# A change to a kernel

A Trainium2 kernel in raw Bass. Each change is traced through the code before it is run; then its result is given, and at the end why.

## The inputs

From the reference program:

~~~python
kernel_name = 'mk_metaformer_d2_conv_nhwc256_r4_c0e1d2'
~~~

The reference program's inputs, by name, type and shape:

~~~text
x: float32 [32, 16, 16, 64]
L0_conv_w1: float32 [3, 3, 64, 64]
L0_conv_b1: float32 [64]
L0_conv_w2: float32 [3, 3, 64, 64]
L0_conv_b2: float32 [64]
L0_ffn_router_w: float32 [8, 64]
L0_ffn_w1: float32 [8, 64, 64]
L0_ffn_b1: float32 [8, 64]
L0_ffn_w2: float32 [8, 64, 64]
L0_ffn_b2: float32 [8, 64]
L1_conv_Wd: float32 [8, 64, 64]
L1_conv_Wc: float32 [64, 512]
L1_conv_bc: float32 [64]
L1_ffn_Wr: float32 [64, 8]
L1_ffn_br: float32 [8]
L1_ffn_W1: float32 [8, 64, 64]
L1_ffn_b1: float32 [8, 64]
L1_ffn_g1: float32 [8, 64]
L1_ffn_be1: float32 [8, 64]
L1_ffn_m1: float32 [8, 64]
L1_ffn_v1: float32 [8, 64]
L1_ffn_W2: float32 [8, 64, 64]
L1_ffn_b2: float32 [8, 64]
L1_ffn_g2: float32 [8, 64]
L1_ffn_be2: float32 [8, 64]
L1_ffn_m2: float32 [8, 64]
L1_ffn_v2: float32 [8, 64]
L1_ffn_Wo: float32 [8, 64, 64]
L1_ffn_bo: float32 [8, 64]
~~~

## The kernel

This version passes the check below. Parts that the changes do not touch are left out, as marked.

~~~python
from contextlib import ExitStack
import concourse.bass as bass
from concourse import mybir
ALU = mybir.AluOpType
ACT = mybir.ActivationFunctionType
AX = mybir.AxisListType
F32 = mybir.dt.float32
F32R = mybir.dt.float32r
P = 128
B, H, W, C = 32, 16, 16, 64
E = 8
T = 4
NP = B // 2
KP = E // 2
CH = P * T
NB = NP // 2
T2 = 2 * T
NG = 4
GP = NP // NG
M = H * W
PADH, PADW = H + 2, W + 2
EPS_C, EPS_T, EPS_BN = 1e-6, 1e-5, 1e-3
ROUNDS = 3
DIRECTIONS = [(0, -1), (1, -1), (1, 0), (1, 1), (0, 1), (-1, 1), (-1, 0), (-1, -1)]
VECS = ["L1_ffn_b1", "L1_ffn_g1", "L1_ffn_be1", "L1_ffn_m1", "L1_ffn_v1",
        "L1_ffn_b2", "L1_ffn_g2", "L1_ffn_be2", "L1_ffn_m2", "L1_ffn_v2"]
ROW = {name: KP * n for n, name in enumerate(VECS)}
ROW_GB1 = KP * len(VECS)
ROW_GB2 = ROW_GB1 + 1
ROW_BC = ROW_GB1 + 2
ROW_ROUTER = ROW_GB1 + 4
ROW_B1 = ROW_ROUTER + E
NROWS = ROW_B1 + E
def wait(eng, sem, value):
    if isinstance(value, int) and value <= 0:
        return
    eng.wait_ge(sem, value)
def rep(ap, axis, n):
    shape = list(ap.shape)
    shape[axis] = n
    return ap.broadcast_to(shape)
def metaformer_kernel(nc, a, out):
    ctx = ExitStack()
    with ctx:
        def sb(name, shape, dt=F32):
            return ctx.enter_context(nc.sbuf_tensor(name, shape, dt))
        sems = {}
        def sem(name):
            sems[name] = ctx.enter_context(nc.semaphore(name))
            return sems[name]
        pair = [ctx.enter_context(nc.psum_tensor(f"pair{i}", [P, 2, 512], F32)) for i in range(4)]
# ... lines 52 to 126 left out
        cw = sb("cw", [P, T2 * E])
        cT = sb("cT", [T2 * E, 2, P])
        c_dram = nc.dram_tensor("c_dram", [NB, 2, E, CH], F32)
        xp = sb("xp", [P, 2, PADH, 2, PADW])
        cvs = sb("cvs", [P, 2, 2, 2, P])
        ln_sum = sb("ln_sum", [P, 2, 2, T2])
        ln_var = sb("ln_var", [P, 2, 2, T2])
        ln_rstd = sb("ln_rstd", [P, 2, 2, T2])
        ln_c = sb("ln_c", [P, 2, 2, T2, C])
        ln_x = sb("ln_x", [P, 2, 2, T2, C])
        xT_flat = xT[:, :, :, :].rearrange("p g c n -> p (g c n)")
        ln_sq = [xT_flat[:, T2 * (C + 1) * st:T2 * (C + 1) * (st + 1)].rearrange("p (t c) -> p t c", c=C + 1) for st in range(2)]
        fsum = sb("fsum", [P, T2, C])
        feat = xT_flat[:, 10 * P:12 * P].rearrange("p (j n) -> p j n", n=C)
        featT = xT_flat[0:C, 12 * P:16 * P]
        fl = sb("fl", [P, 4, T, E])
        fm = sb("fm", [P, 4, T])
        whl = sb("whl", [P, T, 2, E], F32R)
        wT = sb("wT", [2 * E, T * P], F32R)
        wspread = ln_x[:, :, :, :, :].rearrange("p s v t c -> p (s v) (t c)").rearrange("p k (u t n) -> p k u t n", u=2, t=T)
        b2sel = sb("b2sel", [P, KP, 2, E])
        u16 = sb("u16", [2 * E, C])
        ctab = sb("ctab", [P, T * C])
        S = sem
        x_in = [S(f"x_in{g}") for g in range(NG)]
        x_first = [S(f"x_first{half}") for half in range(2)]
        w_gate, w_moe, w_conv, w_ffn, w_vec = S("w_gate"), S("w_moe"), S("w_conv"), S("w_ffn"), S("w_vec")
        consts, consts_v, zeroed = S("consts"), S("consts_v"), S("zeroed")
        vecs_ready, cols_ready = S("vecs_ready"), S("cols_ready")
        neg_shift_dup = S("neg_shift_dup")
        w_hi, router_ready, f2_scaled, b2_sel = (S(n) for n in ("w_hi", "router_ready", "f2_scaled", "b2_sel"))
        own_zero = S("own_zero")
        bn_step, bn_pow, s2_spread = S("bn_step"), S("bn_pow"), S("s2_spread")
        conv_wT, conv_wTs, conv_v, conv_vs = S("conv_wT"), S("conv_wTs"), S("conv_v"), S("conv_vs")
        tok_slot_stats = S("tok_slot_stats")
        tok_mean_var = S("tok_mean_var")
        tok_quarter_var = S("tok_quarter_var")
        tok_half_std = S("tok_half_std")
        tok_inv_std = S("tok_inv_std")
        tok_var_over = S("tok_var_over")
        tok_twice_std = S("tok_twice_std")
        tok_rstd_ready = S("tok_rstd_ready")
        tok_bias_ready = S("tok_bias_ready")
        tok_share_1 = S("tok_share_1")
        tok_share = S("tok_share")
        tok_normed_scalar = S("tok_normed_scalar")
        tok_centred_pool = S("tok_centred_pool")
        tok_normed_pool = S("tok_normed_pool")
        rows_T = S("rows_T")
        rows_T_copied = S("rows_T_copied")
        trace_done = S("trace_done")
        trace_ready = S("trace_ready")
        rtrace_ready = S("rtrace_ready")
        trace_scaled = S("trace_scaled")
        root_trace = S("root_trace")
        gram_done = S("gram_done")
        A_ready = S("A_ready")
        ones_set = S("ones_set")
        ns_square = [S(f"ns_square{g}") for g in range(NG)]
        ns_q = [S(f"ns_q{g}") for g in range(NG)]
        ns_cube = [S(f"ns_cube{g}") for g in range(NG)]
        ns_p = [S(f"ns_p{g}") for g in range(NG)]
        third_vec = S("third_vec")
        third_applied = S("third_applied")
        fourth_vec = S("fourth_vec")
        y_terms = S("y_terms")
        y_ready = S("y_ready")
        conv1_done = S("conv1_done")
        conv1_relu = S("conv1_relu")
        conv2_done = S("conv2_done")
        conv2_tanh = S("conv2_tanh")
        gate_rows_ready = S("gate_rows_ready")
        gate_in_psum = S("gate_in_psum")
        gate_ready = S("gate_ready")
        first_x1 = S("first_x1")
        gated = S("gated")
        x1_ready = S("x1_ready")
        moe_slot_stats = S("moe_slot_stats")
        moe_mean_var = S("moe_mean_var")
        moe_var_eps = S("moe_var_eps")
        moe_rstd_ready = S("moe_rstd_ready")
        moe_centred = S("moe_centred")
        moe_normed = S("moe_normed")
        moe_residual = S("moe_residual")
        tok_T = S("tok_T")
        tok_T_copied = S("tok_T_copied")
        logits_done = S("logits_done")
        route_step = S("route_step")
        route_tanh = S("route_tanh")
        c_T = S("c_T")
        bias_in = S("bias_in")
        c_copied = S("c_copied")
        c_written = S("c_written")
        c_spread = [S(f"c_spread{k}") for k in range(KP)]
        hidden_done = S("hidden_done")
        hidden_gelu = S("hidden_gelu")
        hidden_scaled = S("hidden_scaled")
        second_done = S("second_done")
        moe_y_copied = S("moe_y_copied")
        moe_y_back = S("moe_y_back")
        moe_added = S("moe_added")
        ln_summed = [S(f"ln_summed{st}") for st in range(2)]
        ln_centred = [S(f"ln_centred{st}") for st in range(2)]
        ln_squared = [S(f"ln_squared{st}") for st in range(2)]
        ln_var_ready = [S(f"ln_var_ready{st}") for st in range(2)]
        ln_rstd_ready = [S(f"ln_rstd_ready{st}") for st in range(2)]
        ln_normed = [S(f"ln_normed{st}") for st in range(2)]
        ln_last_normed, ln_eps = S("ln_last_normed"), S("ln_eps")
        mix_T = S("mix_T")
        mix_padded = S("mix_padded")
        conv_done = S("conv_done")
        conv_copied = S("conv_copied")
        mix_back_done = S("mix_back_done")
        mix_added = S("mix_added")
        ffn_T = S("ffn_T")
        ffn_T_copied = S("ffn_T_copied")
        batch_sum = S("batch_sum")
        rt_tensor = S("rt_tensor")
        rt_logits = S("rt_logits")
        rt_vector = S("rt_vector")
        rt_scalar = S("rt_scalar")
        rt_exp_table = S("rt_exp_table")
        rt_spread = S("rt_spread")
        rt_copied_vector = S("rt_copied_vector")
        rt_copied_scalar = S("rt_copied_scalar")
        const_added = S("const_added")
        layer1_done = S("layer1_done")
        layer1_relu = S("layer1_relu")
        layer2_done = S("layer2_done")
        layer2_scaled = S("layer2_scaled")
        layer3_done = S("layer3_done")
        ffn_y_copied = S("ffn_y_copied")
        ffn_y_back = S("ffn_y_back")
        ffn_added = S("ffn_added")
        stored = S("stored")
        x_dram = a["x"].rearrange("b h w c -> (b h w c)").rearrange("(i p n) -> p i n", p=P, n=T * C)
        o_dram = out.rearrange("b h w c -> (b h w c)").rearrange("(i p n) -> p i n", p=P, n=T * C)
        def blk(t, b):
            return t[:, bass.ds(2 * b, 2), :].rearrange("p i (t c) -> p (i t) c", c=C)
        COL_TRACE, COL_THIRD, COL_FOURTH, COL_C1, COL_C2 = 272, 288, 292, 296, 300
        SCALAR_SLOTS = 10
        THIRD = [2.25 ** k / 3.0 for k in range(ROUNDS + 2)]
        def halves(j):
            return slice(C * j, C * (j + 1))
        def group(g):
            return slice(GP * g, GP * (g + 1))
        def state(g, n):
            return bank[g][:, 0:GP * (C + 1)].rearrange("p (i c) -> p i c", c=C + 1)[:, :, 0:n]
        block = ctx.enter_context(nc.Block())
        @block.sync
        def _(sp):
            for half in range(2):
                first = slice(GP // 2 * half, GP // 2 * (half + 1))
                sp.dma_start(x[:, first, :], x_dram[:, first, :]).then_inc(x_first[half], 16)
            for g in range(1, NG):
                sp.dma_start(x[:, GP * g:GP * (g + 1), :], x_dram[:, GP * g:GP * (g + 1), :]).then_inc(x_in[g], 16)
            sp.wait_ge(zeroed, 2)
            for name in VECS:
                sp.dma_start(vec_rows[ROW[name]:ROW[name] + KP, :],
                             a[name].rearrange("(k two) h -> k (two h)", two=2)).then_inc(w_vec, 16)
            for half in range(2):
                s = slice(C * half, C * (half + 1))
                sp.dma_start(vec_rows[ROW_GB1:ROW_GB1 + 1, s], a["L0_conv_b1"].rearrange("(a c) -> a c", a=1)).then_inc(w_vec, 16)
                sp.dma_start(vec_rows[ROW_GB2:ROW_GB2 + 1, s], a["L0_conv_b2"].rearrange("(a c) -> a c", a=1)).then_inc(w_vec, 16)
                sp.dma_start(vec_rows[ROW_ROUTER:ROW_B1, s], a["L0_ffn_router_w"]).then_inc(w_vec, 16)
                sp.dma_start(vec_rows[ROW_B1:NROWS, s], a["L0_ffn_b1"]).then_inc(w_vec, 16)
                sp.dma_start(vec_rows[ROW_BC:ROW_BC + 1, s], a["L1_conv_bc"].rearrange("(a c) -> a c", a=1)).then_inc(w_vec, 16)
            for half in range(2):
                s = slice(C * half, C * (half + 1))
                sp.dma_start(wd[s, :, :], a["L1_conv_Wd"].rearrange("(k two) c e -> two c k e", two=2)[half]).then_inc(w_conv, 16)
            sp.dma_start(wc[:, :, :], a["L1_conv_Wc"].rearrange("o (d e) -> o d e", d=8)).then_inc(w_conv, 16)
            for half in range(2):
                s = slice(C * half, C * (half + 1))
                sp.dma_start(gw1[s, :], a["L0_conv_w1"][1, 1]).then_inc(w_gate, 16)
                sp.dma_start(gw2[s, :], a["L0_conv_w2"][1, 1]).then_inc(w_gate, 16)
            for half in range(2):
                s = slice(C * half, C * (half + 1))
                sp.dma_start(w1f[s, :].rearrange("p (e h) -> p e h", e=E), a["L0_ffn_w1"].rearrange("e c h -> c e h")).then_inc(w_moe, 16)
                sp.dma_start(w2[s, :, :], a["L0_ffn_w2"].rearrange("e h c -> h e c")).then_inc(w_moe, 16)
            for th in range(2):
                for it in range(T):
                    first = T * E * th + it
                    sp.dma_start(b2m[first:first + T * (E - 1) + 1:T, T * th + it, :], a["L0_ffn_b2"]).then_inc(w_moe, 16)
            for half in range(2):
                s = slice(C * half, C * (half + 1))
                sp.dma_start(f1f[s, :].rearrange("p (e h) -> p e h", e=E), a["L1_ffn_W1"].rearrange("e c h -> c e h")).then_inc(w_ffn, 16)
                sp.dma_start(f2[s, :, :], a["L1_ffn_W2"].rearrange("(k two) h o -> two h k o", two=2)[half]).then_inc(w_ffn, 16)
                sp.dma_start(fo[s, :, :], a["L1_ffn_Wo"].rearrange("(k two) h c -> two h k c", two=2)[half]).then_inc(w_ffn, 16)
                sp.dma_start(fo2[s, :, :], a["L1_ffn_Wo"].rearrange("e h c -> h e c")).then_inc(w_ffn, 16)
            for part in range(2):
                sp.dma_start(bo[E * part:E * (part + 1), :], a["L1_ffn_bo"]).then_inc(w_ffn, 16)
            sp.dma_start(wr[:, :], a["L1_ffn_Wr"]).then_inc(w_ffn, 16)
            sp.dma_start(br[:, :], rep(a["L1_ffn_br"].rearrange("(a e) -> a e", a=1), 0, P)).then_inc(w_ffn, 16)
            for b in range(NB):
                sp.wait_ge(c_copied, b + 1)
                sp.dma_start(c_dram.ap()[b].rearrange("h e (r n) -> (h e r) n", r=T), cT[:, b % 2, :]).then_inc(c_written, 16)
                sp.wait_ge(c_written, 16 * (b + 1))
                for k in range(KP):
                    wait(sp, hidden_scaled, KP * (b - 2) + k + 1)
                    wait(sp, c_spread[k], 32 * b)
                    for th in range(2):
                        sp.dma_start(spread[b % 2][halves(th), 2 * k:2 * k + 2, :, :].rearrange("p e i n -> p (e i n)"),
                                     rep(c_dram.ap()[b, th, 2 * k:2 * k + 2].rearrange("(a e) n -> a (e n)", a=1), 0, C)).then_inc(c_spread[k], 16)
            for b in range(NB):
                sp.wait_ge(ffn_added, b + 1)
                sp.dma_start(o_dram[:, 2 * b:2 * b + 2, :], x[:, 2 * b:2 * b + 2, :]).then_inc(stored, 16)
            sp.wait_ge(stored, 16 * NB)
        R_U16, R_FEAT, R_FEATT, R_LOG, R_MAX, R_SUB, R_SUM, R_REC, R_W, R_WH, R_WL, R_CTAB = range(1, 13)
        W_GATE, W_VEC, W_MOE, W_CONV, W_FFN = 64, 16 * (len(VECS) + 10), 16 * 12, 48, 16 * 12
        def pair_of(product, n):
            if product == "layer1":
                at = 2 * n - 1 + max(0, (n - 3) // 4) if n else 0
            elif product == "layer2":
                at = 2 * n + 2 + max(0, (n - 2) // 4)
            else:
                at = 9 * n + 13
            return pair[(3, 1, 0)[at % 3]]
        @block.gpsimd
        def _(pool):
            g = nc.gpsimd
            g.memset(neg_half[:, :], -0.5).then_inc(consts, 1)
            g.memset(pos_half[:, :], 0.5).then_inc(consts, 1)
            g.memset(vec_rows[:, :], 0.0).then_inc(zeroed, 1)
            g.memset(b2m[:, :, :], 0.0).then_inc(zeroed, 1)
            g.memset(ident[:, :], 0.0).then_inc(consts, 1)
            g.memset(half_ident[:, :], 0.0).then_inc(consts, 1)
            g.memset(half_mean[:, :], 0.0).then_inc(consts, 1)
            g.memset(sel_f[:, :, :], 0.0).then_inc(consts, 1)
            g.memset(same_img[:, :], 0.0).then_inc(consts, 1)
            for e in range(E):
                g.memset(rank[:, :].rearrange("p (h e r) -> p h e r", h=2, e=E)[:, :, e, :], float(E - e)).then_inc(consts, 1)
            pool.wait_ge(consts, 15)
            g.memset(same_img[0:C, 0:C], 1.0).then_inc(consts, 1)
            pool.wait_ge(consts, 16)
            g.memset(same_img[C:P, C:P], 1.0).then_inc(consts, 1)
            pool.wait_ge(consts, 17)
            def fill(tile, value, base, pattern):
                return g.affine_select(out=tile, in_=tile, compare_op=ALU.not_equal, fill=value, base=base,
                                       pattern=pattern, channel_multiplier=1)
            fill(ident[:, :], 1.0, 0, [[-1, P]]).then_inc(consts, 1)
            n = 18
            for tile, value, step in ((half_ident, 0.5, (0, -C)), (half_mean, 1.0 / B, (0, -C, C))):
                for base in step:
                    pool.wait_ge(consts, n)
                    fill(tile[:, :], value, base, [[-1, tile.shape[1]]]).then_inc(consts, 1)
                    n += 1
            for base in (0, -E):
                pool.wait_ge(consts, n)
                fill(sel_f[:, :, :].rearrange("p k (u h) -> p k u h", u=2), 1.0, base, [[-2, KP], [-1, 2], [0, C]]).then_inc(consts, 1)
                n += 1
            pool.wait_ge(zeroed, 2)
            def tok_norm_pool(gr):
                slots = slice(SCALAR_SLOTS, 16)
                rows = x[:, group(gr), :].rearrange("p i (t c) -> p (i t) c", c=C)[:, slots, :]
                normed = xn[:, group(gr), :].rearrange("p i (t c) -> p (i t) c", c=C)[:, slots, :]
                over = lambda col: rep(col.rearrange("p (n o) -> p n o", o=1), 2, C)
                pool.wait_ge(tok_mean_var, gr + 1)
                g.tensor_tensor(normed, rows, over(mv2[:, gr % 2, slots, 0]), ALU.subtract).then_inc(tok_centred_pool, 1)
                pool.wait_ge(tok_centred_pool, gr + 1)
                pool.wait_ge(tok_rstd_ready, gr + 1)
                g.tensor_tensor(normed, normed, over(tok_rstd[:, gr % 2, slots]), ALU.mult).then_inc(tok_normed_pool, 1)
            def root_of_trace(gr):
                pool.wait_ge(trace_scaled, gr + 1)
                g.tensor_tensor(root[:, group(gr)], trm[:, group(gr)], pos_half[:, 0:GP], ALU.pow).then_inc(root_trace, 1)
            tok_norm_pool(0)
            tok_norm_pool(1)
            root_of_trace(0)
            tok_norm_pool(2)
            root_of_trace(1)
            tok_norm_pool(3)
            g.memset(xp[:, :, :, :, :], 0.0).then_inc(consts_v, 1)
            g.memset(router[:, :, :], 0.0).then_inc(consts_v, 1)
            g.memset(fsum[:, :, :], 0.0).then_inc(consts_v, 1)
            pool.wait_ge(consts_v, 3)
            root_of_trace(2)
            root_of_trace(3)
            pool.wait_ge(cols_ready, 1)
            col = lambda name: cols[:, ROW[name]:ROW[name] + KP]
            for i, n in enumerate("12"):
                g.tensor_scalar(bn_t[:, 2 * i, :], col("L1_ffn_v" + n), EPS_BN, None, ALU.add).then_inc(bn_step, 1)
            for i in range(2):
                pool.wait_ge(bn_step, i + 1)
                g.tensor_tensor(bn_t[:, 2 * i + 1, :], bn_t[:, 2 * i, :], neg_half[:, 0:KP], ALU.pow).then_inc(bn_pow, 1)
            for i, (n, bn) in enumerate((("1", bn1), ("2", bn2))):
                pool.wait_ge(bn_pow, i + 1)
                k = 2 + 4 * i
                g.tensor_tensor(bn[:, 0, :], bn_t[:, 2 * i + 1, :], col("L1_ffn_g" + n), ALU.mult).then_inc(bn_step, 1)
                g.tensor_tensor(bn_t[:, 2 * i, :], col("L1_ffn_b" + n), col("L1_ffn_m" + n), ALU.subtract).then_inc(bn_step, 1)
                pool.wait_ge(bn_step, k + 2)
# ... lines 416 to 438 left out
            def moe_sub(b):
                if b >= NB:
                    return
                pool.wait_ge(moe_normed, b)
                g.tensor_tensor(xc[:, :, :], blk(x, b), rep(mv[:, 0:T2, 0].rearrange("p (n o) -> p n o", o=1), 2, C),
                                ALU.subtract).then_inc(moe_centred, 1)
# ... lines 445 to 453 left out
            def moe_resid(b):
                if b >= NB:
                    return
                pool.wait_ge(moe_normed, b + 1)
                xb = blk(x, b).rearrange("p (i t) c -> p t i c", i=2)
                g.tensor_tensor(xb, xb, xnb[:, b % 2].rearrange("p (t i) c -> p t i c", i=2), ALU.add).then_inc(moe_residual, 1)
# ... lines 460 to 480 left out
            def ln_scale(st, b):
                pool.wait_ge(ln_var_ready[st], b + 1)
                wait(pool, ln_normed[st], b - 1)
                g.tensor_tensor(ln_rstd[:, st, b % 2, :], ln_var[:, st, b % 2, :], neg_half[:, 0:T2], ALU.pow).then_inc(ln_rstd_ready[st], 1)
# ... lines 485 to 510 left out
        def _(dve):
            v = nc.vector
            def over(col, n, c=C):
                return rep(col.rearrange("p (n o) -> p n o", o=1), 2, c)
# ... lines 515 to 569 left out
            def normal(gr):
                dve.wait_ge(rtrace_ready, gr + 1)
                dve.wait_ge(gram_done, gr + 1)
                v.tensor_tensor(Pm[:, group(gr), 0:C], state(gr, C), over(rtrace[:, group(gr)], GP), ALU.mult).then_inc(A_ready, 1)
            def take_q(gr, k):
                n = C + 1 if k % 2 else C
                dve.wait_ge(ns_square[gr], k + 1)
                v.scalar_tensor_tensor(out=Qm[:, group(gr), 0:n], in0=state(gr, n), scalar=-THIRD[k], in1=Pm[:, group(gr), 0:n],
                                       op0=ALU.mult, op1=ALU.add).then_inc(ns_q[gr], 1)
                if k == 0:
                    v.tensor_copy(Qm[:, group(gr), C:C + 1], state(gr, C + 1)[:, :, C:C + 1]).then_inc(ns_q[gr], 1)
            def take_p(gr, k):
                n = C if k % 2 else C + 1
                dve.wait_ge(ns_cube[gr], k + 1)
                v.scalar_tensor_tensor(out=Pm[:, group(gr), 0:n], in0=state(gr, n), scalar=-THIRD[k], in1=Qm[:, group(gr), 0:n],
                                       op0=ALU.mult, op1=ALU.add).then_inc(ns_p[gr], 1)
            def apply_third(gr):
                gs = group(gr)
                dve.wait_ge(third_vec, gr + 1)
                v.scalar_tensor_tensor(out=cvec[:, gs], in0=bank[gr][:, COL_THIRD:COL_THIRD + GP], scalar=-THIRD[ROUNDS], in1=Qm[:, gs, C],
                                       op0=ALU.mult, op1=ALU.add).then_inc(third_applied, 1)
# ... lines 591 to 598 left out
            def gate_rows(gr):
                gs = group(gr)
                dve.wait_ge(conv2_tanh, gr + 1)
                v.scalar_tensor_tensor(out=gspread[:, gs, :], in0=over(g2[:, gs], GP), scalar=1.0,
                                       in1=rep(half_ident[:, :].rearrange("p (o c) -> p o c", o=1), 1, GP),
                                       op0=ALU.add, op1=ALU.mult).then_inc(gate_rows_ready, 1)
            def moe_stat(b, t):
                if b >= NB:
                    return
                if t == 0:
                    wait(dve, x1_ready, b)
                    wait(dve, moe_mean_var, b)
                v.bn_stats(stats[:, t, :], blk(x, b)[:, t, :]).then_inc(moe_slot_stats, 1)
            def moe_aggr(b):
                dve.wait_ge(moe_slot_stats, T2 * (b + 1))
                wait(dve, moe_var_eps, b)
                wait(dve, moe_centred, b)
                for t in range(T2):
                    last = v.bn_aggr(mv[:, t, :], stats[:, t, :])
                last.then_inc(moe_mean_var, 1)
            def moe_stats(b):
                for t in range(T2):
                    moe_stat(b, t)
                moe_aggr(b)
            def moe_sub(b):
                dve.wait_ge(moe_mean_var, b + 1)
                wait(dve, moe_normed, b)
                v.tensor_tensor(xc[:, :, :], blk(x, b), over(mv[:, 0:T2, 0], T2), ALU.subtract).then_inc(moe_centred, 1)
# ... lines 627 to 634 left out
            ROUTE = 16
            def route(b, part, ahead=NB):
                base = ROUTE * b
                lg = bank[7][:, 0:T2 * E]
                mx = lambda i: m12[:, i, :]
                by_e = lambda flat: flat.rearrange("p (h e r) -> p h r e", h=2, e=E)
                bc = lambda col: rep(col.rearrange("p (h r o) -> p h r o", h=2, o=1), 3, E)
                TT = v.tensor_tensor
                def step(n, after):
                    dve.wait_ge(route_step, base + after)
                if part == 0:
                    dve.wait_ge(logits_done, b + 1)
                    v.tensor_reduce(mx(0), by_e(lg), AX.X, ALU.max).then_inc(route_step, 1)
                    moe_stat(ahead, 0)
                    step(2, 1)
                    TT(by_e(raw1), by_e(lg), bc(mx(0)), ALU.is_equal).then_inc(route_step, 1)
                    moe_stat(ahead, 1)
                    step(3, 2)
                    TT(raw1, raw1, rank[:, :], ALU.mult).then_inc(route_step, 1)
                    moe_stat(ahead, 2)
                    step(4, 3)
                    v.tensor_reduce(mx(2), by_e(raw1), AX.X, ALU.max).then_inc(route_step, 1)
                    moe_stat(ahead, 3)
                    step(5, 4)
                    TT(by_e(one1[:, :]), by_e(raw1), bc(mx(2)), ALU.is_equal).then_inc(route_step, 1)
                    moe_stat(ahead, 4)
                    step(6, 5)
                    v.scalar_tensor_tensor(out=tmp, in0=one1[:, :], scalar=-3.0e38, in1=lg, op0=ALU.mult, op1=ALU.add).then_inc(route_step, 1)
                    moe_stat(ahead, 5)
                    step(7, 6)
                    v.tensor_reduce(mx(1), by_e(tmp), AX.X, ALU.max).then_inc(route_step, 1)
                    step(8, 7)
                    wait(dve, route_tanh, b)
                    TT(mx(4), mx(1), mx(0), ALU.subtract).then_inc(route_step, 1)
                    TT(by_e(one2), by_e(tmp), bc(mx(1)), ALU.is_equal).then_inc(route_step, 1)
                if part == 1:
                    step(10, 9)
                    TT(one2, one2, rank[:, :], ALU.mult).then_inc(route_step, 1)
                    moe_stat(ahead, 6)
                    step(11, 10)
                    v.tensor_reduce(mx(3), by_e(one2), AX.X, ALU.max).then_inc(route_step, 1)
                    moe_stat(ahead, 7)
                    step(12, 11)
                    TT(by_e(one2), by_e(one2), bc(mx(3)), ALU.is_equal).then_inc(route_step, 1)
                    step(13, 12)
                    TT(diff, one2, one1[:, :], ALU.subtract).then_inc(route_step, 1)
                    TT(both[:, :], one1[:, :], one2, ALU.add).then_inc(route_step, 1)
                if part == 2:
                    dve.wait_ge(route_tanh, b + 1)
                    step(15, 14)
                    TT(by_e(diff), by_e(diff), bc(mx(5)), ALU.mult).then_inc(route_step, 1)
                    step(16, 15)
                    wait(dve, c_T, b)
                    TT(cw[:, :], diff, both[:, :], ALU.add).then_inc(route_step, 1)
            def moe_add(b):
                dve.wait_ge(moe_y_back, b + 1)
                dve.wait_ge(moe_residual, b + 1)
                xb = x[:, 2 * b:2 * b + 2, :].rearrange("p i n -> p (i n)")
                v.tensor_tensor(xb, xb, bank[7 if b == NB - 1 else 6], ALU.add).then_inc(moe_added, 1)
            def moe_scale(b, k):
                N = KP * b + k
                dve.wait_ge(c_spread[k], 32 * (b + 1))
                dve.wait_ge(hidden_gelu, 2 * N + 2)
                wait(dve, second_done, N - 1)
                v.tensor_tensor(scaled[:, N % 2].rearrange("p u i n -> p i u n"),
                                pair[N % 2][:, :, :].rearrange("p i (u n) -> p i u n", u=2),
                                spread[b % 2][:, 2 * k:2 * k + 2, :, :].rearrange("p u i n -> p i u n"), ALU.mult).then_inc(hidden_scaled, 1)
            def ln_start(st, b):
                if st:
                    dve.wait_ge(mix_added, b + 1)
                else:
                    dve.wait_ge(moe_added, b + 1)
                v.tensor_reduce(ln_sum[:, st, b % 2, :], blk(x, b), AX.X, ALU.add).then_inc(ln_summed[st], 1)
                dve.wait_ge(ln_summed[st], b + 1)
                wait(dve, ln_squared[st], b - 1)
                wait(dve, ln_normed[st], b - 1)
                v.scalar_tensor_tensor(out=ln_c[:, st, b % 2], in0=over(ln_sum[:, st, b % 2, :], T2), scalar=-1.0 / C, in1=blk(x, b),
                                       op0=ALU.mult, op1=ALU.add).then_inc(ln_centred[st], 1)
            def ln_vars(st, b):
                dve.wait_ge(ln_squared[st], b + 1)
                dve.wait_ge(ln_eps, st + 1)
                wait(dve, ln_rstd_ready[st], b - 1)
                v.tensor_reduce(ln_var[:, st, b % 2, :], ln_sq[st], AX.X, ALU.add).then_inc(ln_var_ready[st], 1)
            def ln_mult(st, b):
                dve.wait_ge(ln_rstd_ready[st], b + 1)
                wait(dve, ffn_T if st else mix_T, b - 1)
                xc_ = ln_c[:, st, b % 2].rearrange("p (i t) c -> p t i c", i=2)
                rs_ = rep(ln_rstd[:, st, b % 2, :].rearrange("p (i t o) -> p t i o", i=2, o=1), 3, C)
                v.tensor_tensor(ln_x[:, st, b % 2].rearrange("p (t i) c -> p t i c", i=2), xc_, rs_,
                                ALU.mult).then_inc(ln_last_normed if st else ln_normed[0], 1)
            def mix_add(b):
                dve.wait_ge(mix_back_done, b + 1)
                xb = x[:, 2 * b:2 * b + 2, :].rearrange("p i n -> p (i n)")
                v.tensor_tensor(xb, xb, bank[7], ALU.add).then_inc(mix_added, 1)
            def scale_f2():
                dve.wait_ge(s2_spread, 1)
                dve.wait_ge(w_ffn, W_FFN)
                for j in range(2):
                    s2 = bank[6][halves(j), :].rearrange("p (k n) -> p k n", n=P)[:, :, halves(j)]
                    v.tensor_tensor(f2[halves(j), :, :], f2[halves(j), :, :], s2, ALU.mult).then_inc(f2_scaled, 1)
            def x1_gated(b):
                dve.wait_ge(gate_ready, 1)
                gx = blk(xn, 0).rearrange("p (i t) c -> p i t c", t=T)
                gb = rep(gate[:, 0:2, :].rearrange("p i (o c) -> p i o c", o=1), 2, T)
                v.tensor_tensor(gx, gx, gb, ALU.mult).then_inc(first_x1, 1)
            def x1_added(b):
                dve.wait_ge(first_x1, 1)
                v.tensor_tensor(blk(x, 0), blk(x, 0), blk(xn, 0), ALU.add).then_inc(first_x1, 1)
                dve.wait_ge(first_x1, 2)
            tok_stats(0, 0, 16)
            tok_aggr(0)
            tok_stats(1, 0, 6)
            tok_chain(0, 6)
            tok_stats(1, 11, 16)
            tok_aggr(1)
            tok_stats(2, 0, 6)
            tok_chain(1, 6)
            tok_stats(2, 11, 16)
            traces(0)
            tok_aggr(2)
            dve.wait_ge(ones_set, 1)
            normal(0)
            tok_stats(3, 0, 6)
            tok_chain(2, 6)
            take_q(0, 0)
            tok_stats(3, 11, 16)
            tok_aggr(3)
            traces(1)
            take_p(0, 0)
            normal(1)
            tok_chain(3)
            take_q(0, 1)
            take_q(1, 0)
            take_p(0, 1)
            take_p(1, 0)
            take_q(0, 2)
            take_q(1, 1)
            traces(2)
            take_p(0, 2)
            take_p(1, 1)
            normal(2)
            take_q(0, 3)
            take_q(1, 2)
            apply_third(0)
            take_p(1, 2)
            apply_fourth(0)
            take_q(1, 3)
            traces(3)
            apply_third(1)
            normal(3)
            apply_fourth(1)
            gate_rows(0)
            take_q(2, 0)
            gate_rows(1)
            take_q(3, 0)
            take_p(2, 0)
            x1_gated(0)
            take_p(3, 0)
            take_q(2, 1)
            x1_added(0)
            take_q(3, 1)
            take_p(2, 1)
            take_p(3, 1)
            scale_f2()
            moe_stats(0)
            take_q(2, 2)
            take_q(3, 2)
            moe_sub(0)
            take_p(2, 2)
            take_p(3, 2)
            take_q(2, 3)
            take_q(3, 3)
            apply_third(2)
            apply_third(3)
            apply_fourth(2)
            apply_fourth(3)
            moe_mult(0)
            gate_rows(2)
            gate_rows(3)
            moe_stats(1)
            moe_sub(1)
            moe_mult(1)
            dve.wait_ge(bn_step, 11)
            dve.wait_ge(own_zero, 1)
            for half in range(2):
                flat = b2sel[halves(half), :, :, :].rearrange("p k s e -> p (k s e)")
                step = 2 * E + 2
                for part in range(2):
                    first = E * part + half
                    v.tensor_copy(flat[:, first:first + (KP - 1) * step + 1:step], bn2[halves(half), 1, :]).then_inc(b2_sel, 1)
            for half in range(2):
                for two in range(2):
                    v.tensor_copy(neg_shift2[halves(half), :, two], bn2[halves(two), 2, :]).then_inc(neg_shift_dup, 1)
            for part in range(3):
                route(0, part)
            moe_stats(2)
            for part in range(2):
                route(1, part)
            moe_stats(3)
            for b in range(NB - 1):
                if b == 0:
                    route(1, 2)
                moe_scale(b, 0)
                if b:
                    route(b + 1, 2)
                moe_scale(b, 1)
                if b == NB - 2:
                    ln_start(0, 0)
                moe_scale(b, 2)
                if b:
                    moe_add(b - 1)
                if b + 2 < NB:
                    route(b + 2, 0, b + 4)
                moe_scale(b, 3)
                if b + 2 < NB:
                    route(b + 2, 1, b + 4)
                if b + 4 < NB:
                    moe_aggr(b + 4)
            b = NB - 1
            moe_scale(b, 0)
            ln_vars(0, 0)
            moe_scale(b, 1)
            ln_start(0, 1)
            ln_mult(0, 0)
            moe_scale(b, 2)
            moe_add(b - 1)
            ln_vars(0, 1)
            moe_scale(b, 3)
            ln_start(0, 2)
            ln_mult(0, 1)
            moe_add(b)
            ln_vars(0, 2)
            for b in range(NB + 1):
                if b + 3 < NB:
                    ln_start(0, b + 3)
                if b + 2 < NB:
                    ln_mult(0, b + 2)
                if 1 <= b <= NB:
                    mix_add(b - 1)
                    ln_start(1, b - 1)
                if b + 3 < NB:
                    ln_vars(0, b + 3)
                if 1 <= b <= NB:
                    ln_vars(1, b - 1)
            ln_mult(1, NB - 1)
            def rstep(n, ins):
                ins.then_inc(rt_vector, 1)
            dve.wait_ge(rt_tensor, 1)
            rstep(R_U16, v.tensor_tensor(u16[:, :], bank[4][0:2 * E, 0:C], bo[:, :], ALU.add))
            dve.wait_ge(rt_tensor, 2)
            rstep(R_FEAT, v.tensor_copy(feat[:, :, :].rearrange("p t c -> p (t c)"), bank[0][:, 0:T * C]))
            dve.wait_ge(rt_tensor, 3)
            rstep(R_FEATT, v.tensor_copy(featT[:, :], bank[1][0:C, :]))
            dve.wait_ge(rt_logits, 1)
            brb = rep(br[:, :].rearrange("p (o e) -> p o e", o=1), 1, T)
            rstep(R_LOG, v.tensor_tensor(fl[:, 0], bank[0][:, 0:T * E].rearrange("p (t e) -> p t e", t=T), brb, ALU.add))
            dve.wait_ge(rt_vector, R_LOG)
            rstep(R_MAX, v.tensor_reduce(fm[:, 0, :], fl[:, 0], AX.X, ALU.max))
            dve.wait_ge(rt_vector, R_MAX)
            rstep(R_SUB, v.tensor_tensor(fl[:, 1], fl[:, 0], over(fm[:, 0, :], T, E), ALU.subtract))
            dve.wait_ge(rt_scalar, 1)
            rstep(R_SUM, v.tensor_reduce(fm[:, 1, :], fl[:, 2], AX.X, ALU.add))
            dve.wait_ge(rt_vector, R_SUM)
            rstep(R_REC, v.reciprocal(fm[:, 2, :], fm[:, 1, :]))
            dve.wait_ge(rt_vector, R_REC)
            rstep(R_W, v.tensor_tensor(fl[:, 3], fl[:, 2], over(fm[:, 2, :], T, E), ALU.mult))
            dve.wait_ge(rt_vector, R_W)
            rstep(R_WH, v.tensor_copy(whl[:, :, 0, :], fl[:, 3]))
            dve.wait_ge(rt_vector, R_WH)
            rstep(R_WL, v.tensor_tensor(whl[:, :, 1, :], fl[:, 3], whl[:, :, 0, :].bitcast(F32), ALU.subtract))
            def spread_in(k):
                dve.wait_ge(rt_spread, k + 1)
                v.tensor_copy(wspread[:, k].rearrange("p u t n -> p (u t n)"), bank[4][:, :]).then_inc(rt_copied_vector, 1)
            def ffn_scale(n):
                k = n % KP
                dve.wait_ge(layer2_done, n + 1)
                wait(dve, layer3_done, n - 1)
                if k % 2:
                    dve.wait_ge(rt_copied_scalar, k // 2 + 1)
                else:
                    dve.wait_ge(rt_copied_vector, k // 2 + 1)
                for u in range(2):
                    h = pair_of("layer2", n)[:, u, :].rearrange("p (j n) -> p j n", j=2)
                    w = rep(wspread[:, k, u].rearrange("p (o t) n -> p o (t n)", o=1), 1, 2)
                    v.scalar_tensor_tensor(out=hid2[:, n % 2, u, :].rearrange("p (j n) -> p j n", j=2), in0=h,
                                           scalar=neg_shift2[:, k, u:u + 1], in1=w, op0=ALU.max, op1=ALU.mult).then_inc(layer2_scaled, 1)
            def ffn_add(b):
                dve.wait_ge(ffn_y_back, b + 1)
                dve.wait_ge(const_added, b + 1)
                xb = x[:, 2 * b:2 * b + 2, :].rearrange("p i n -> p (i n)")
                v.tensor_tensor(xb, xb, pair_of("back", b)[:, 0, :], ALU.add).then_inc(ffn_added, 1)
            spread_in(0)
            dve.wait_ge(neg_shift_dup, 4)
            ffn_scale(0)
            spread_in(2)
            dve.wait_ge(rt_tensor, 5)
            rstep(R_CTAB, v.tensor_copy(ctab[:, :], bank[4][:, 0:T * C]))
            for n in range(1, KP * NB):
                ffn_scale(n)
                if n > KP and n % KP == 1:
                    ffn_add(n // KP - 1)
            ffn_add(NB - 1)
        @block.scalar
        def _(act_e):
            s = nc.scalar
            def half_std_of(gr):
                act_e.wait_ge(tok_quarter_var, gr + 1)
                wait(act_e, tok_twice_std, gr - 1)
                s.activation(half_std[:, gr % 2, :], quarter_var[:, gr % 2, :], ACT.Sqrt).then_inc(tok_half_std, 1)
            def tok_norm(gr):
                act_e.wait_ge(tok_bias_ready, gr + 1)
                xg = x[:, group(gr), :].rearrange("p i (t c) -> p (i t) c", c=C)
                ng = xn[:, group(gr), :].rearrange("p i (t c) -> p (i t) c", c=C)
                for t in range(SCALAR_SLOTS):
                    last = s.activation(ng[:, t, :], xg[:, t, :], ACT.Identity, scale=tok_rstd[:, gr % 2, t:t + 1],
                                        bias=tok_bias[:, gr % 2, t:t + 1])
                last.then_inc(tok_normed_scalar, 1)
            def rows_copy(gr):
                wait(act_e, gram_done, gr - 1)
                for c in range(2):
                    act_e.wait_ge(rows_T, 2 * gr + c + 1)
                    s.activation(xT[:, gr % 2, c, :], bank[4 + c][:, :], ACT.Copy).then_inc(rows_T_copied, 1)
            def gate_relu(gr):
                act_e.wait_ge(conv1_done, gr + 1)
                act_e.wait_ge(cols_ready, 1)
                s.activation(g1[:, group(gr)], bank[gr][:, COL_C1:COL_C1 + GP], ACT.Relu, bias=cols[:, ROW_GB1:ROW_GB1 + 1]).then_inc(conv1_relu, 1)
            def gate_tanh(gr):
                act_e.wait_ge(conv2_done, gr + 1)
                act_e.wait_ge(cols_ready, 2)
                s.activation(g2[:, group(gr)], bank[gr][:, COL_C2:COL_C2 + GP], ACT.Tanh, scale=0.5, bias=half_gb2[:, 0:1]).then_inc(conv2_tanh, 1)
            def gate_out(gr):
                act_e.wait_ge(gate_in_psum, gr + 1)
                s.activation(gate[:, group(gr), :].rearrange("p i c -> p (i c)"), bank[4 + gr % 2][:, 0:GP * C], ACT.Copy).then_inc(gate_ready, 1)
            half_std_of(0)
            tok_norm(0)
            half_std_of(1)
            rows_copy(0)
            tok_norm(1)
            half_std_of(2)
            rows_copy(1)
            act_e.wait_ge(vecs_ready, 1)
            s.activation(cols[:, :], bank[7][:, 0:NROWS], ACT.Copy).then_inc(cols_ready, 1)
            act_e.wait_ge(cols_ready, 1)
            s.activation(half_gb2[:, :], cols[:, ROW_GB2:ROW_GB2 + 1], ACT.Copy, scale=0.5).then_inc(cols_ready, 1)
            tok_norm(2)
            half_std_of(3)
            act_e.wait_ge(conv_wT, 1)
            s.activation(wdT[:, :, 0, :], bank[6][0:C, :].rearrange("p (d c) -> p d c", d=8), ACT.Copy).then_inc(conv_wTs, 1)
            rows_copy(2)
            tok_norm(3)
            s.activation(wdT[:, :, 1, :], bank[6][0:C, :].rearrange("p (d c) -> p d c", d=8), ACT.Copy).then_inc(conv_wTs, 1)
            rows_copy(3)
            act_e.wait_ge(conv_wT, 2)
            s.activation(wcT[:, :, :].rearrange("p d c -> p (d c)"), bank[7][0:C, :], ACT.Copy).then_inc(conv_wTs, 1)
            act_e.wait_ge(consts_v, 2)
            for i in range(2):
                s.activation(router[halves(i), i, :], cols[halves(i), ROW_ROUTER:ROW_B1], ACT.Copy).then_inc(router_ready, 1)
            act_e.wait_ge(consts, 24)
            s.activation(sel[:, :, :], sel_f[:, :, :], ACT.Copy).then_inc(w_hi, 1)
            gate_relu(0)
            gate_tanh(0)
            gate_relu(1)
            gate_tanh(1)
            gate_out(0)
            gate_out(1)
            act_e.wait_ge(conv_v, 1)
            s.activation(vconv[:, :, :], bank[7][:, :].rearrange("p (d o) -> p d o", d=8), ACT.Copy).then_inc(conv_vs, 1)
            def evac_x(b):
                act_e.wait_ge(tok_T, b + 1)
                wait(act_e, hidden_done, KP * (b - 2))
                s.activation(xs[:, b % 3, :], bank[6], ACT.Copy).then_inc(tok_T_copied, 1)
            def tanh(b):
                act_e.wait_ge(route_step, 16 * b + 8)
                wait(act_e, route_step, 16 * (b - 1) + 15)
                s.activation(m12[:, 5, :], m12[:, 4, :], ACT.Tanh, scale=0.5).then_inc(route_tanh, 1)
            def c_copy(b):
                act_e.wait_ge(c_T, b + 1)
                wait(act_e, c_written, 16 * (b - 1))
                wait(act_e, second_done, KP * (b - 2) + 1)
                s.activation(cT[:, b % 2, :], bank[7][0:T2 * E, P:2 * P], ACT.Copy, scale=0.5).then_inc(c_copied, 1)
            def evac_y(b):
                act_e.wait_ge(second_done, KP * (b + 1))
                wait(act_e, moe_y_back, b)
                s.activation(yTs[:, :].rearrange("p (h n) -> p h n", h=2), pair[2][:, :, 0:2 * P], ACT.Copy).then_inc(moe_y_copied, 1)
            def gelu(b, k):
                N = KP * b + k
                act_e.wait_ge(hidden_done, N + 1)
                for u in range(2):
                    h = pair[N % 2][:, :, 2 * P * u:2 * P * (u + 1)]
                    e = ROW_B1 + 2 * k + u
                    s.activation(h, h, ACT.Gelu, bias=cols[:, e:e + 1]).then_inc(hidden_gelu, 1)
            def ln_square(st, b):
                act_e.wait_ge(ln_centred[st], b + 1)
                wait(act_e, ln_var_ready[st], b)
                s.activation(ln_sq[st][:, :, 0:C], ln_c[:, st, b % 2], ACT.Square, scale=0.125).then_inc(ln_squared[st], 1)
            def mix_pad(b):
                act_e.wait_ge(mix_T, b + 1)
                wait(act_e, conv_done, b - 1)
                src = bank[6][:, :].rearrange("p (t i r w) -> p i r w t", t=T, i=2, r=H)
                for j in range(2):
                    dst = xp[:, b % 2, 1:H + 1, j, 1:W + 1].rearrange("p r (w t) -> p r w t", t=T)
                    last = s.activation(dst, src[:, j], ACT.Copy)
                last.then_inc(mix_padded, 1)
            def mix_bias(b):
                act_e.wait_ge(conv_done, b + 1)
                wait(act_e, mix_back_done, b - 1)
                for i in range(2):
                    src = pair[2 * (b % 2)][:, i, 0:2 * P].rearrange("p (r j q u) -> p u j r q", r=H, j=2, u=2)
                    for u in range(2):
                        last = s.activation(cvs[:, b % 2, i, u, :].rearrange("p (j r q) -> p j r q", j=2, r=H), src[:, u], ACT.Identity,
                                            bias=cols[:, ROW_BC:ROW_BC + 1])
                last.then_inc(conv_copied, 1)
            def ffn_in(b):
                act_e.wait_ge(ffn_T, b + 1)
                s.activation(xs_ffn[:, b, :], bank[2 + b % 2][:, :], ACT.Copy).then_inc(ffn_T_copied, 1)
            evac_x(0)
            gate_relu(2)
            gate_relu(3)
            gate_tanh(2)
            gate_tanh(3)
            gate_out(2)
            gate_out(3)
            evac_x(1)
            tanh(0)
            c_copy(0)
            for b in range(NB):
                gelu(b, 0)
                if b == 0:
                    tanh(1)
                if b + 2 < NB:
                    evac_x(b + 2)
                if b == NB - 1:
                    ln_square(0, 0)
                gelu(b, 1)
                if b:
                    evac_y(b - 1)
                if b + 1 < NB:
                    c_copy(b + 1)
                gelu(b, 2)
                if b == NB - 1:
                    ln_square(0, 1)
                gelu(b, 3)
                if b + 2 < NB:
                    tanh(b + 2)
            act_e.wait_ge(consts_v, 1)
            mix_pad(0)
            evac_y(NB - 1)
            ln_square(0, 2)
            for b in range(NB + 3):
                if b + 1 < NB:
                    mix_pad(b + 1)
                if b + 3 < NB:
                    ln_square(0, b + 3)
                if b < NB:
                    mix_bias(b)
                if 1 <= b < NB + 1:
                    ln_square(1, b - 1)
                if b == NB - 1:
                    s.activation(fm[:, 3, :], neg_half[:, 0:T], ACT.Exp).then_inc(rt_exp_table, 1)
                if b >= 3:
                    ffn_in(b - 3)
            def first_relu(n):
                k = n % KP
                act_e.wait_ge(layer1_done, n + 1)
                wait(act_e, layer2_done, n - 1)
                s.activation(hid1[:, n % 2, :, :], pair_of("layer1", n)[:, :, :], ACT.Relu, scale=bn1[:, 0, k:k + 1],
                             bias=bn1[:, 1, k:k + 1]).then_inc(layer1_relu, 1)
            def evac_f(b):
                act_e.wait_ge(layer3_done, KP * (b + 1))
                wait(act_e, ffn_y_back, b)
                s.activation(yTf[:, :, :], pair[2][:, :, 0:2 * P], ACT.Copy).then_inc(ffn_y_copied, 1)
            act_e.wait_ge(bn_step, 11)
            first_relu(0)
# ... lines 1108 to 1121 left out
        def _(pe):
            t = nc.tensor
            def traces(gr):
                pe.wait_ge(tok_share, gr + 1)
                t.matmul(bank[gr][:, COL_TRACE:COL_TRACE + 16], same_img[:, :], share[:, gr % 2, :], start=True, stop=True).then_inc(trace_done, 1)
# ... lines 1127 to 1162 left out
            def third(gr):
                pe.wait_ge(ns_q[gr], ROUNDS + 2)
                for i in range(GP):
                    for j in range(2):
                        last = t.matmul(bank[gr][halves(j), COL_THIRD + i:COL_THIRD + i + 1], Pm[halves(j), GP * gr + i, 0:C],
                                        Qm[halves(j), GP * gr + i, C:C + 1], start=True, stop=True)
                last.then_inc(third_vec, 1)
# ... lines 1170 to 1176 left out
            def gate_conv1(gr):
                pe.wait_ge(y_ready, gr + 1)
                pe.wait_ge(w_gate, W_GATE)
                for j in range(2):
                    last = t.matmul(bank[gr][halves(j), COL_C1:COL_C1 + GP], gw1[halves(j), :], yv[halves(j), group(gr)], start=True, stop=True)
                last.then_inc(conv1_done, 1)
            def gate_conv2(gr):
                pe.wait_ge(conv1_relu, gr + 1)
                for j in range(2):
                    last = t.matmul(bank[gr][halves(j), COL_C2:COL_C2 + GP], gw2[halves(j), :], g1[halves(j), group(gr)], start=True, stop=True)
                last.then_inc(conv2_done, 1)
            def gate_spread(gr):
                pe.wait_ge(gate_rows_ready, gr + 1)
                wait(pe, gate_ready, gr - 1)
                pe.wait_ge(rows_T_copied, 2 * NG)
                t.matmul(bank[4 + gr % 2][:, 0:GP * C], same_img[:, :], gspread[:, group(gr), :].rearrange("p i c -> p (i c)"),
                         start=True, stop=True).then_inc(gate_in_psum, 1)
# ... lines 1194 to 1275 left out
            def moe_logits(b):
                pe.wait_ge(tok_T_copied, b + 1)
                wait(pe, c_copied, b)
                o = bank[7][:, 0:T2 * E].rearrange("p (h e i u) -> p h u i e", h=2, e=E, i=2)
                for j in range(T):
                    last = t.matmul(o[:, j // 2, j % 2], xs[:, b % 3, P * j:P * (j + 1)], router[:, :, :], start=True, stop=True)
                last.then_inc(logits_done, 1)
            def moe_c(b):
                pe.wait_ge(route_step, 16 * (b + 1))
                t.transpose(bank[7][0:T2 * E, P:2 * P], cw[:, :], ident[:, :]).then_inc(c_T, 1)
            def moe_first(b, k):
                N = KP * b + k
# ... lines 1288 to 1297 left out
            def moe_bias(b):
                wait(pe, moe_y_copied, b)
                pe.wait_ge(c_copied, b + 1)
                for th in (1, 0):
                    for u in range(2):
                        for i in range(2):
                            last = t.matmul(pair[2][halves(i), th, P * u:P * (u + 1)], b2m[:, 4 * th + 2 * i + u, :], cT[:, b % 2, :],
                                            start=(u == 0), stop=False)
                    if th:
                        last.then_inc(bias_in, 1)
            def moe_second(b, k):
                N = KP * b + k
# ... lines 1310 to 1320 left out
            def moe_back(b):
                pe.wait_ge(moe_y_copied, b + 1)
                wait(pe, tok_T_copied, min(b + 3, NB))
                if b == NB - 1:
                    pe.wait_ge(c_copied, NB)
                o = bank[7 if b == NB - 1 else 6].rearrange("p (i t c) -> p t i c", i=2, t=T)
                for j in range(T):
# ... lines 1328 to 1502 left out
            def weights_out(k):
                for u in range(2):
                    one = rep(sel[0:2 * E, k, C * u:C * u + 1], 1, P)
                    last = t.matmul(bank[4 + k % 2][:, 2 * P * u:2 * P * (u + 1)], one, wT[:, :].rearrange("p (t n) -> p t n", t=T)[:, :, 0:C],
                                    start=True, stop=True)
                last.then_inc(rt_spread, 1)
# ... lines 1509 to 1533 left out
_INS = ['x', 'L0_conv_w1', 'L0_conv_b1', 'L0_conv_w2', 'L0_conv_b2', 'L0_ffn_router_w', 'L0_ffn_w1', 'L0_ffn_b1',
# ... lines 1535 to 1537 left out
_OUTS = [((32, 16, 16, 64), 'float32')]
def kernel(**inputs):
# ... lines 1540 to 1545 left out
    for name in _INS:
        arr = _np.ascontiguousarray(inputs[name])
        arrays[f"in_{name}_dram"] = arr
        args[name] = nc.dram_tensor(f"in_{name}_dram", arr.shape, _mybir.dt.from_np(arr.dtype), kind="ExternalInput").ap()
    outs = []
    for i, (shape, dtype) in enumerate(_OUTS):
        dt = _mybir.dt.from_np(_np.dtype(dtype))
        outs.append(nc.dram_tensor(f"out_{i}_dram", shape, dt, kind="ExternalOutput").ap())
# ... lines 1554 to 1558 left out
~~~

## The check

Each version is built for the chip and then run in the instruction-level simulator with its race detector on. The run must end, and the outputs must be finite and agree with the reference within bounds. A version can fail by a data race, a semaphore race, a deadlock, NaN or inf, wrong values, a read of memory that it has not written, or a refusal by the build. The simulator fills memory that was never written with NaN and refuses most reads of bytes that still belong to an earlier tile.

## Change 1, to the kernel above

~~~diff
--- before.py
+++ after.py
@@ -216,7 +216,7 @@
         c_T = S("c_T")
         bias_in = S("bias_in")
         c_copied = S("c_copied")
-        c_written = S("c_written")
+        c_written = [S(f"c_written{h}") for h in range(2)]
         c_spread = [S(f"c_spread{k}") for k in range(KP)]
         hidden_done = S("hidden_done")
         hidden_gelu = S("hidden_gelu")
@@ -318,9 +318,7 @@
             sp.dma_start(wr[:, :], a["L1_ffn_Wr"]).then_inc(w_ffn, 16)
             sp.dma_start(br[:, :], rep(a["L1_ffn_br"].rearrange("(a e) -> a e", a=1), 0, P)).then_inc(w_ffn, 16)
             for b in range(NB):
-                sp.wait_ge(c_copied, b + 1)
-                sp.dma_start(c_dram.ap()[b].rearrange("h e (r n) -> (h e r) n", r=T), cT[:, b % 2, :]).then_inc(c_written, 16)
-                sp.wait_ge(c_written, 16 * (b + 1))
+                sp.wait_ge(c_written[b % 2], 16 * (b // 2 + 1))
                 for k in range(KP):
                     wait(sp, hidden_scaled, KP * (b - 2) + k + 1)
                     wait(sp, c_spread[k], 32 * b)
@@ -828,15 +826,11 @@
             for part in range(3):
                 route(0, part)
             moe_stats(2)
-            for part in range(2):
+            for part in range(3):
                 route(1, part)
             moe_stats(3)
             for b in range(NB - 1):
-                if b == 0:
-                    route(1, 2)
                 moe_scale(b, 0)
-                if b:
-                    route(b + 1, 2)
                 moe_scale(b, 1)
                 if b == NB - 2:
                     ln_start(0, 0)
@@ -848,6 +842,7 @@
                 moe_scale(b, 3)
                 if b + 2 < NB:
                     route(b + 2, 1, b + 4)
+                    route(b + 2, 2)
                 if b + 4 < NB:
                     moe_aggr(b + 4)
             b = NB - 1
@@ -1009,9 +1004,11 @@
                 s.activation(m12[:, 5, :], m12[:, 4, :], ACT.Tanh, scale=0.5).then_inc(route_tanh, 1)
             def c_copy(b):
                 act_e.wait_ge(c_T, b + 1)
-                wait(act_e, c_written, 16 * (b - 1))
+                wait(act_e, c_written[b % 2], 16 * (b // 2))
                 wait(act_e, second_done, KP * (b - 2) + 1)
                 s.activation(cT[:, b % 2, :], bank[7][0:T2 * E, P:2 * P], ACT.Copy, scale=0.5).then_inc(c_copied, 1)
+                act_e.wait_ge(c_copied, b + 1)
+                act_e.dma_start(c_dram.ap()[b].rearrange("h e (r n) -> (h e r) n", r=T), cT[:, b % 2, :]).then_inc(c_written[b % 2], 16)
             def evac_y(b):
                 act_e.wait_ge(second_done, KP * (b + 1))
                 wait(act_e, moe_y_back, b)
~~~

### Trace

1. The hunks, in order.
   - `c_written` becomes two semaphores, indexed by block parity.
   - SP loses its `c_copied` wait and the store `cT[:, b % 2, :]` to `c_dram[b]`. It now waits `c_written[b % 2]` for `16 * (b // 2 + 1)`.
   - DVE prologue: `route(1, 2)` moves ahead of `moe_stats(3)`. In the loop, `route(b + 1, 2)` after `moe_scale(b, 0)` goes away.
   - DVE loop end: `route(b + 2, 2)` is added after `route(b + 2, 1)`. It touches `diff`, `both`, `cw`, `m12[5]`, `route_step`.
   - ACT `c_copy(b)`: the reuse wait becomes `c_written[b % 2]` >= `16 * (b // 2)`, followed by a self wait on `c_copied` and the store DMA.

2. Coverage of the routes. NB = 16/2 = 8. The prologue does part 2 for blocks 0 and 1. Loop trips b = 0..5 satisfy `b + 2 < NB` and do blocks 2..7. Trip 6 does none. Each block gets its 16 increments of `route_step` in the old order (parts 0, 1, 2), so bases 16b still hold.

3. Store values. Block 0: `c_copy(0)` skips the wait (0), copies, waits `c_copied` >= 1, then issues a DMA adding 16 to `c_written[0]`. SP waits 16. Block 1: `c_written[1]`, wait value 0, SP waits 16. Block 2: ACT waits `c_written[0]` >= 16, then adds to 32; SP waits 32. Block 5: ACT waits `c_written[1]` >= 32, SP waits 48. Block 7: ACT waits 48, SP waits 64. Every value is reachable.

4. Can two stores in flight fill one wait together? The Trainium skill's DMA page warns that two DMAs in flight on one semaphore can pass a wait early. Stores 0 and 1 can overlap, but they use different semaphores. Stores 0 and 2 share one, and store 2 is issued after `wait(act_e, c_written[b % 2], 16 * (b // 2))` saw the full 16 of store 0. That line closes the mix.

5. Does the DMA read `cT` before the ACTIVATE has landed? Both come from the ACT queue, and issue is not completion. `act_e.wait_ge(c_copied, b + 1)` sits between them, and the increment is attached to the ACTIVATE. Block 2: it needs 3, and only the third copy can supply it. Ordered.

6. Is `cT` overwritten while read? Slot 0 is rewritten by `c_copy(2)`. The DMA reader, store 0, is covered by `c_written[0]` >= 16. The PE reader is `moe_bias(0)`; `wait(act_e, second_done, KP * (b - 2) + 1)` is untouched and still asks for 1. For block 7 it asks 4·5+1 = 21. `moe_bias` still waits on `c_copied`.

7. SP's readers of `c_dram[b]` follow the full count of store b, whose target is a distinct `c_dram` block. `spread[b % 2]` reuse keeps `hidden_scaled` and `c_spread[k]` waits. The dropped `c_copied` wait is implied, since store b is issued only after that count.

8. Legality: the DMA is a plain float32 SBUF to DRAM copy, with no cast. ACT is one of the two hardware-generated DMA issuers per the DMA page. The access patterns are the ones SP used. One semaphore is added; the printed declarations come to 153, against the 256 on the core, of which some are reserved. Printed uses of `c_written` are all indexed; unseen lines cannot be judged.

9. Deadlock, prologue. DVE now waits in `route(1, 2)` for `route_tanh` >= 2 before `moe_stats(3)`. `tanh(1)` follows `gelu(0, 0)`, which needs `hidden_done` >= 1 from PE. Could PE need block 3 statistics before that? Transposing block 3 into bank 6 would need block 2 evacuated first, and `evac_x(2)` comes after `tanh(1)` on ACT. The old program also put `route(1, 2)` before `moe_scale(0, 0)`, so only `moe_stats(3)` was crossed. Pool's block 2 work depends on `moe_stats(2)`, still earlier. `tanh(1)` itself needs `route_step` >= 24 and >= 15, both issued. `moe_first`'s body is partly left out, but no printed edge makes a cycle.

10. Deadlock, loop, b = 0. `route(2, 2)` waits `route_tanh` >= 3. `tanh(2)` follows `gelu(0, 3)` directly. `moe_scale(0, 3)`, before it on DVE, already waits `hidden_gelu` >= 8, thus `gelu(0, 3)` finished. `tanh(2)` needs `route_step` >= 40 (part 0 of block 2) and >= 31 (`route(1, 2)`), both earlier on DVE. It proceeds.

11. The second wait of `route(2, 2)` is `c_T` >= 2, i.e. `moe_c(1)`. `route(2, 0)` had waited `logits_done` >= 3, and `moe_logits(2)` waits `c_copied` >= 2, which comes from `c_copy(1)` after `c_T` >= 2. So it is already met. Trip 3 gives the same: `route(5, 2)` needs `c_T` >= 5; `moe_logits(5)` waited `c_copied` >= 5. Trip 5: `route(7, 2)` needs 7; `moe_logits(7)` waited 7. No cycle.

12. ACT's new waits: `c_copy(2)` follows `gelu(1, 1)` and waits for store 0. That DMA was issued by ACT itself with no dependence on SP, so nothing circular arises. The final stores are awaited by SP at 64 on each parity.

13. Scratch hazards from the shorter distance. `diff` is read and rewritten after `step(15, 14)`; `both` at step 14 is read after `step(16, 15)`. The next block's part 0 now comes after part 2, as before. `m12[5]` for block b is rewritten only past `16 * (b - 1) + 15`. `m12[4]` waits `route_tanh`. `cw` waits `c_T`. The aliases of `diff`, `raw1` and `tmp` are in left out lines, but relative order among route parts is unchanged.

14. Bank 7. `moe_c(b)` may run sooner. Could DVE still read logits there? It waits `route_step` >= 16(b+1), past the last logits read at step 6. `moe_logits(b + 1)` waits `c_copied` >= b+1, past ACT's read. Part 2 of the route reads no logits. Both collisions are excluded.

15. Statistics. `moe_stat(b + 4, t)` calls remain in parts 0 and 1; part 2 makes none, and `moe_aggr(b + 4)` still follows. Delaying it behind `tanh(b + 2)` blocks nothing that `tanh` needs.

16. Weighing. The riskiest new access is the ACT-issued read of `cT`, closed by `act_e.wait_ge(c_copied, b + 1)` and by the parity semaphore for reuse. The riskiest wait is `route(b + 2, 2)`, closed by the `hidden_gelu` wait in `moe_scale(b, 3)`. The residual risk lies in the unseen PE order. The forecast is a pass.

Verdict before the run: it passes the check (chance of passing: 91 in 100).

### Result

The version passed the check. It also gave the right result on a Trainium2 chip.

## Why change 1 passed

A near version failed with a semaphore race:

~~~text
SemaphoreRace: Activation (I-2081) increments semaphore 199:c_written from 16 to 32 and is not ordered after SP (I-110)'s wait for it >= 16, which can be met by Activation (I-2066) (incremented it to 16) and also by this update: on hardware the wait may pass after either.
~~~

From that version to this one:

~~~diff
--- before.py
+++ after.py
@@ -217,5 +217,5 @@
         bias_in = S("bias_in")
         c_copied = S("c_copied")
-        c_written = S("c_written")
+        c_written = [S(f"c_written{h}") for h in range(2)]
         c_spread = [S(f"c_spread{k}") for k in range(KP)]
         hidden_done = S("hidden_done")
@@ -319,5 +319,5 @@
             sp.dma_start(br[:, :], rep(a["L1_ffn_br"].rearrange("(a e) -> a e", a=1), 0, P)).then_inc(w_ffn, 16)
             for b in range(NB):
-                sp.wait_ge(c_written, 16 * (b + 1))
+                sp.wait_ge(c_written[b % 2], 16 * (b // 2 + 1))
                 for k in range(KP):
                     wait(sp, hidden_scaled, KP * (b - 2) + k + 1)
@@ -1005,9 +1005,9 @@
             def c_copy(b):
                 act_e.wait_ge(c_T, b + 1)
-                wait(act_e, c_written, 16 * (b - 1))
+                wait(act_e, c_written[b % 2], 16 * (b // 2))
                 wait(act_e, second_done, KP * (b - 2) + 1)
                 s.activation(cT[:, b % 2, :], bank[7][0:T2 * E, P:2 * P], ACT.Copy, scale=0.5).then_inc(c_copied, 1)
                 act_e.wait_ge(c_copied, b + 1)
-                act_e.dma_start(c_dram.ap()[b].rearrange("h e (r n) -> (h e r) n", r=T), cT[:, b % 2, :]).then_inc(c_written, 16)
+                act_e.dma_start(c_dram.ap()[b].rearrange("h e (r n) -> (h e r) n", r=T), cT[:, b % 2, :]).then_inc(c_written[b % 2], 16)
             def evac_y(b):
                 act_e.wait_ge(second_done, KP * (b + 1))
~~~

The weak place is the count that SP waits on. In the near version one `c_written` served all stores. `c_copy(1)` had a reuse wait of 0, so nothing tied its store to SP's `c_written` >= 16 for block 0 or to the landing of store 0. The message names that increment, 16 to 32 (I-2081, likely store 1; I-2066 likely store 0). Its rule: an increment that could also meet a wait must be ordered after that wait or after the increments that the wait counted.

Splitting by parity puts store 1 on `c_written[1]`. The next increment of `c_written[0]` is store 2. It is ordered after SP's wait by a printed chain. SP's wait comes before its `c_spread[k]` DMAs. `moe_scale(0, 3)` on DVE waits for `c_spread[3]` >= 32, and `route(2, 2)` follows it in DVE order. `moe_c(2)` needs `route_step` >= 48, and `c_copy(2)` needs `c_T` >= 3. Store b + 2 follows SP's wait for b in the same way up to block 7.

`wait(act_e, c_written[b % 2], 16 * (b // 2))` also keeps two stores on one semaphore from being in flight together. That is the hazard of the DMA page in the Trainium skill, where engine completions of two DMAs fill one count. `act_e.wait_ge(c_copied, b + 1)` orders the copy before the store reads `cT`.

The trace in hindsight. The forecast was right. Step 4 decided it: it named the shared count and separated stores 0 and 1 by parity. The line it quotes orders store 2 after store 0 has landed, not after SP's wait for 16 has passed, and that first order is enough. The steps never state the second; it follows from `c_spread[3]` >= 32, `route_step` >= 48 and `c_T` >= 3. Steps 9 and 13 rested partly on left-out lines (`moe_first`, the aliases of `diff`, `raw1` and `tmp`); the pass settles those doubts for the simulator, and the chip run gave the right result.

To carry over. When a DMA moves to another queue and its issuer no longer passes the consumer's wait, check for each semaphore that the next increment is ordered after that wait or after the increments that the wait counted.
